# A change to a kernel

A Trainium2 kernel in raw Bass. Each change is traced through the code before it is run; then its result is given, and at the end why.

## The inputs

From the reference program:

~~~python
kernel_name = 'mk_pixart_seq_d4_seqx_r8_2205f4'
~~~

The reference program's inputs, by name, type and shape:

~~~text
x: float32 [32, 128, 128]
cond_1024: float32 [32, 128]
ctx_1024: float32 [32, 77, 128]
mask_BxS2_bf1: bool [32, 77]
mask_SxS_bk0: bool [128, 128]
L0_xcond_adaLN_W: float32 [128, 1152]
L0_xcond_adaLN_b: float32 [1152]
L0_xcond_norm1_w: float32 [128]
L0_xcond_qkv_W: float32 [128, 384]
L0_xcond_attn_out_W: float32 [128, 128]
L0_xcond_normc_w: float32 [128]
L0_xcond_cq_W: float32 [128, 128]
L0_xcond_ck_W: float32 [128, 128]
L0_xcond_cv_W: float32 [128, 128]
L0_xcond_co_W: float32 [128, 128]
L0_xcond_norm2_w: float32 [128]
L0_xcond_mlp_W1: float32 [128, 512]
L0_xcond_mlp_b1: float32 [512]
L0_xcond_mlp_W2: float32 [512, 128]
L0_xcond_mlp_b2: float32 [128]
L1_xcond_ln_gamma: float32 [128]
L1_xcond_ln_beta: float32 [128]
L1_xcond_Wq: float32 [128, 128]
L1_xcond_Wk: float32 [128, 128]
L1_xcond_Wv: float32 [128, 128]
L1_xcond_router_W: float32 [384, 3]
L1_xcond_router_b: float32 [3]
L1_xcond_e_w1: float32 [3, 384, 256]
L1_xcond_e_b1: float32 [3, 256]
L1_xcond_e_w2: float32 [3, 256, 128]
L1_xcond_e_b2: float32 [3, 128]
L1_xcond_gate_w1: float32 [384, 128]
L1_xcond_gate_b1: float32 [128]
L1_xcond_gate_w2: float32 [128, 128]
L1_xcond_gate_b2: float32 [128]
L1_xcond_out_w: float32 [128, 128]
L1_xcond_out_b: float32 [128]
L2_xcond_Wq: float32 [128, 128]
L2_xcond_bq: float32 [128]
L2_xcond_Wkv: float32 [128, 256]
L2_xcond_bkv: float32 [256]
L2_xcond_Wp: float32 [128, 128]
L2_xcond_bp: float32 [128]
L2_xcond_Wss_q: float32 [128, 256]
L2_xcond_bss_q: float32 [256]
L2_xcond_Wss_kv: float32 [128, 256]
L2_xcond_bss_kv: float32 [256]
L3_xcond_ln1_g: float32 [128]
L3_xcond_ln1_b: float32 [128]
L3_xcond_aff1_w: float32 [128, 256]
L3_xcond_aff1_b: float32 [256]
L3_xcond_ln2_g: float32 [128]
L3_xcond_ln2_b: float32 [128]
L3_xcond_aff2_w: float32 [128, 256]
L3_xcond_aff2_b: float32 [256]
L3_xcond_sa_qw: float32 [128, 128]
L3_xcond_sa_qb: float32 [128]
L3_xcond_sa_kw: float32 [128, 128]
L3_xcond_sa_kb: float32 [128]
L3_xcond_sa_vw: float32 [128, 128]
L3_xcond_sa_vb: float32 [128]
L3_xcond_sa_ow: float32 [128, 128]
L3_xcond_sa_ob: float32 [128]
L3_xcond_ca_qw: float32 [128, 128]
L3_xcond_ca_qb: float32 [128]
L3_xcond_ca_kw: float32 [128, 128]
L3_xcond_ca_kb: float32 [128]
L3_xcond_ca_vw: float32 [128, 128]
L3_xcond_ca_vb: float32 [128]
L3_xcond_ca_ow: float32 [128, 128]
L3_xcond_ca_ob: float32 [128]
L3_xcond_ffn_w1: float32 [128, 512]
L3_xcond_ffn_b1: float32 [512]
L3_xcond_ffn_w2: float32 [512, 128]
L3_xcond_ffn_b2: float32 [128]
~~~

## The kernel

This version passes the check below. Parts that the changes do not touch are left out, as marked.

~~~python
from contextlib import ExitStack
import numpy as np
import concourse.bass as bass
from concourse import mybir
F32 = mybir.dt.float32
F32R = mybir.dt.float32r
BF16 = mybir.dt.bfloat16
U8 = mybir.dt.uint8
U32 = mybir.dt.uint32
ALU = mybir.AluOpType
ACT = mybir.ActivationFunctionType
AX_X = mybir.AxisListType.X
B, S, D = 32, 128, 128
NH, HD = 16, 8
NG, NJ, TILE = 4, 4, 32
SK = 77
NE, RH, DFF = 3, 256, 512
EPS = 1e-5
HEAD_SCALE = float(HD) ** -0.5
L1_SCALE = float(D) ** -0.5
MASKED = -(2.0 ** 96)
QUAD = 4
PACKS = [
# ... lines 24 to 35 left out
    ("w_l3", [("l3_aff1", 2 * D), ("l3_aff1_b", 2), ("l3_aff2", 2 * D), ("l3_aff2_b", 2),
# ... lines 37 to 39 left out
              ("l3_w1", DFF), ("l3_b1", 4), ("l3_w2", 4 * D)]),
]
ROWS = ["l0_b2", "l2_ob", "l3s_ob", "l3c_ob", "l3_b2", "l1_ob", "l1_gb2", "l1_router_b"]
EARLY, LATE = ("w_ada", "w_l0", "w_mlp"), ("w_l2", "w_l3")
PACK_COLS = {p: sum(n for _, n in items) for p, items in PACKS}
NB = B // QUAD
NQ = 5 * NB
WAYS = 8
# ... lines 48 to 54 stand in the diff
    def wait_ge(self, sem, value):
        if value > self.met.get(id(sem), 0):
            self.engine.wait_ge(sem, value)
            self.met[id(sem)] = value
class Layer:
    def __init__(self, name, first, nk, mask):
        self.name, self.first, self.nk, self.mask = name, first, nk, mask
        self.rope = name == "l0"
        self.gated = name in ("l0", "l0c")
        self.wq, self.wk, self.wv, self.wo = (f"{name}_{s}" for s in "qkvo")
LAYERS = [Layer("l0", 0, S, "qk"), Layer("l0c", NB, SK, "kv"),
# ... lines 66 to 70 left out
        self.index, self.k, self.slot, self.kind, self.q, self.c = index, k, slot, kind, q, q % NB
# ... lines 72 to 76 left out
    for phase, (lo, hi) in enumerate(PHASES):
# ... lines 78 to 87 left out
    for i, (_, slot, kind, q) in enumerate(found):
# ... lines 89 to 92 left out
NORMS = norms()
NORM_OF = {(it.kind, it.q): it for it in NORMS}
# ... lines 95 to 106 left out
def expert_uses():
    uses = []
    for c in range(NC + 1):
        now, last = c < NC, c >= 1
        hidden = [("hid", c, k) for k in range(7)] if now else []
        uses += hidden[0:2]
        if last:
            uses += [("gate", c - 1, 0)]
        uses += hidden[2:4]
        if last:
            uses += [("mix", c - 1, 0)]
        uses += hidden[4:7]
# ... lines 119 to 133 stand in the diff
            return ctx.enter_context(nc.sbuf_tensor(name, shape, dt))
        def psum(name, shape):
            return ctx.enter_context(nc.psum_tensor(name, shape, F32))
        def sem(name):
            return ctx.enter_context(nc.semaphore(name))
        gates_hbm = nc.dram_tensor("gates_hbm", (3, B, D), F32, kind="Internal").ap()
        x = sb("x", [S, B, D])
        ctxT = sb("ctxT", [D, B, SK])
        normT = sb("normT", [D, B, S])
        packs = {p: sb("pack_" + p, [128, PACK_COLS[p]]) for p in ("const", "cond", "w_l1")}
        layers_w = sb("layers_w", [128, max(sum(PACK_COLS[p] for p in group) for group in (EARLY, LATE))])
        for group in (EARLY, LATE):
            at = 0
# ... lines 147 to 149 left out
        W = {}
        for p, items in PACKS:
            at = 0
# ... lines 153 to 158 left out
        R = {name: rows_bc[:, k, :] for k, name in enumerate(ROWS)}
# ... lines 160 to 177 left out
        g_bc = [shared[:, B * SK // 2 + i * QUAD * D:B * SK // 2 + (i + 1) * QUAD * D] for i in range(2)]
        xkn = [shared[:, i * QUAD * SK:(i + 1) * QUAD * SK] for i in range(3)]
        ctx_tok = [shared[:, 3 * QUAD * SK + i * QUAD * D:3 * QUAD * SK + (i + 1) * QUAD * D] for i in range(3)]
# ... lines 181 to 183 left out
        mv = [[sb(f"mv{f}{i}", [128, QUAD, 2]) for i in range(2)] for f in range(2)]
        logv = [sb(f"logv{f}", [128, QUAD]) for f in range(2)]
        rst = [[sb(f"rst{f}{i}", [128, QUAD]) for i in range(2)] for f in range(2)]
        xh = [sb(f"xh{f}", [128, QUAD, D]) for f in range(2)]
        hat = sb("hat", [128, QUAD * S])
        gated = [sb(f"gated{i}", [128, QUAD * D]) for i in range(2)]
# ... lines 190 to 193 left out
        VCOLS = QUAD * NH * TILE
# ... lines 195 to 204 left out
        scores = psum("scores", [128, NG, 512])
        row_scores = psum("row_scores", [128, 2, 512])
        turn_bank, av_bank = psum("turns", [128, 512]), psum("weighed", [128, 512])
        banks = [scores[:, j, :] for j in range(NG)] + [row_scores[:, j, :] for j in range(2)] + [turn_bank[:, :], av_bank[:, :]]
        nat_cols, attn_cols, max_cols = slice(0, 2 * S), slice(2 * S, 3 * S), slice(3 * S, 3 * S + S // 2)
        ld = {key: sem("ld_" + key) for key in ["mask_qk", "mask_kv", "ctx", "neg_row", "rows", "gate_rows"]
              + [p_ for p_, _ in PACKS] + [f"x{c}" for c in range(NB)]
              + [f"g{i}" for i in range(2)] + [f"ctx_tok{i}" for i in range(3)]}
        pack_of = {name: p_ for p_, items in PACKS for name, _ in items}
        stored, gates_stored = sem("stored"), sem("gates_stored")
        def L(name):
# ... lines 216 to 222 stand in the diff
        qr_done, v_done, qblk_done, kblk_r_done = sem("qr_done"), sem("v_done"), sem("qblk_done"), sem("kblk_r_done")
        rows_in, rows_done, max_done = sem("rows_in"), sem("rows_done"), sem("max_done")
        hi_done, lo_done, negm_turned, nblk_done = sem("hi_done"), sem("lo_done"), sem("negm_turned"), sem("nblk_done")
        scores_done, shifted, exp_done, av_done = sem("scores_done"), sem("shifted"), sem("exp_done"), sem("av_done")
        pair_done, nat_done, rden_done, attn_done = sem("pair_done"), sem("nat_done"), sem("rden_done"), sem("attn_done")
        attn_turned, attnT_done, wo_done, wo_read = sem("attn_turned"), sem("attnT_done"), sem("wo_done"), sem("wo_read")
        x_gated, x_biased, ffn_biased = sem("x_gated"), sem("x_biased"), sem("ffn_biased")
        mlp_in, mlp_act, mlp_out, mlp_read, mlp_delta, mlp_added = (
            sem("mlp_" + s) for s in ("in", "act", "out", "read", "delta", "added"))
        anchors_in, anchors_mm, anchors_done = sem("anchors_in"), sem("anchors_mm"), sem("anchors_done")
        a_stats, a_aggr, a_var, a_rstd, a_xhat, a_back, a_nx = (
            sem("a_" + s) for s in ("stats", "aggr", "var", "rstd", "xhat", "back", "nx"))
        a_proj, a_qkv, a_scores, a_max, a_exp, a_rden, a_pn, a_pturned, a_pT, a_ev_mm, a_ev = (
            sem("a_" + s) for s in ("proj", "qkv", "scores", "max", "exp", "rden", "pn", "pturned", "pT", "ev_mm", "ev"))
        a_logits, a_logged, a_rmax, a_rexp, a_rr, a_probs = (
            sem("a_" + s) for s in ("logits", "logged", "rmax", "rexp", "rr", "probs"))
        sig_c_done, silu_c_done = sem("sig_c_done"), sem("silu_c_done")
        mod_mm, mod_done, fold_in, fold_mm, fold_done = (sem("mod_mm"), sem("mod_done"), sem("fold_in"), sem("fold_mm"),
# ... lines 241 to 244 left out
        ffn_in, ffn_act, ffn_out, ffn_x = sem("ffn_in"), sem("ffn_act"), sem("ffn_out"), sem("ffn_x")
        l2mod = {n: sb(n + "_mod", [128, 2, B]) for n in MODS}
        l2A = {n: sb(n + "A", [128, B]) for n in MODS}
        l3B = {n: sb(n + "B", [128, B]) for n in ("l3_1", "l3_2")}
        silu_c, sig_c = sb("silu_c", [128, B]), sb("sig_c", [128, B])
        def affine(it):
            seqs = slice(it.c * QUAD, (it.c + 1) * QUAD)
            if it.kind in ("l0", "l0c", "l0m"):
                i = ("l0", "l0c", "l0m").index(it.kind)
                return l0A[i][:, seqs], l0mod[:, 3 * i, seqs], dve_setup, DVE_AT[f"l0A{i}"]
            if it.kind in ("l2k", "l2"):
                n = {"l2k": "l2k", "l2": "l2q"}[it.kind]
                return l2A[n][:, seqs], l2mod[n][:, 1, seqs], mod_done, 2 * len(MODS)
            n = {"l3s": "l3_1", "l3f": "l3_2"}[it.kind]
            return l2A[n][:, seqs], l3B[n][:, seqs], mod_done, 2 * len(MODS)
        def quad(t, c):
            return t[:, c * QUAD:(c + 1) * QUAD, :].rearrange("p b s -> p (b s)")
        def norm_source(it, s):
# ... lines 263 to 268 stand in the diff
            return xkn[it.c % 3] if it.kind == "l2k" else xn[it.q % 3]
        def by_seq(t):
            return t.rearrange("p (b s) -> p b s", b=QUAD)
        def kv_source(q):
            layer, c = layer_of(q), q % NB
            if layer.name in ("l0c", "l3c"):
                return quad(ctxT, c)
            return xkn[c % 3] if layer.name == "l2" else xn[q % 3]
        def x_after(q):
            return (x_gated if layer_of(q).gated else wo_read), q + 1
        def x_before(q):
            if q < NB:
                return ld[f"x{q}"], 16
            return (e_added, NC) if layer_of(q).name == "l2" else x_after(q - NB)
        def norm_source_ready(it):
# ... lines 284 to 291 stand in the diff
            return (rope_done, 2 * q + 2) if layer_of(q).rope else (k_done, q - NB + 1)
        mq, lift_q, neg_f, live_rows = (p[0][:, i, :] for i in range(4))
        gates, gate_rows = p[1][0:B, 0:3, :], p[1][0:B, 3:6, :]
        USES = expert_uses()
        USE_AT = {u: k for k, u in enumerate(USES)}
        E_FREED = {"hid": lambda c, k: (e_hid, 7 * c + k + 1), "mix": lambda c, i: (e_in, 2 * c + i + 1),
                   "gate": lambda c, i: (e_gz, c + 1)}
        def expert_bank(what, c, k):
            return banks[USE_AT[what, c, k] % 6]
        def expert_bank_freed(what, c, k):
            at = USE_AT[what, c, k]
            if at < 6:
                return a_probs, B
            before, c0, k0 = USES[at - 6]
            return E_FREED[before](c0, k0)
        half = lambda t, i: t[:, PAIR * i:PAIR * (i + 1), :]
        flat = lambda t: t.rearrange("p a b -> p (a b)")
        four = lambda i, k: p[i][:, NJ * k:NJ * (k + 1), :]
        e_sigs = [[half(four(0, k), i) for k in range(2)] for i in range(2)]
        e_gate_h = [half(four(0, 2), i) for i in range(2)]
        e_gates = [half(four(0, 3), i) for i in range(2)]
        e_gzs = [half(four(1, 0), i) for i in range(2)]
        e_deltas = [half(four(1, 1), i) for i in range(2)]
        e_mix_in = [flat(four(1, 2 + i)[:, 0:NE, :]) for i in range(2)]
        e_mix = [[qblk[h][:, i * S:(i + 1) * S] for i in range(2)] for h in range(2)]
        e_mixed_out = [half(by_seq(hat[:, :]), i) for i in range(2)]
        e_h = [[work[:, k, i * PAIR * S:(i + 1) * PAIR * S] for k in range(2 * NE)] for i in range(2)]
        mlp_h = [[work[:, 4 * i + f, :] for f in range(4)] for i in range(2)]
# ... lines 320 to 340 stand in the diff
            w.wait_ge(ld["cond"], 16)
            for c in range(9):
                mm = e.matmul(turn_bank[:, c * B:(c + 1) * B], W["l0_ada"][:, c * 128:(c + 1) * 128], condT,
                              start=True, stop=True)
            mm.then_inc(pe_setup, 1)
            for i in range(3):
                at = (3 * i + 2) * D
                mm = e.matmul(row_scores[0:B, 0, i * D:(i + 1) * D], condT, W["l0_ada"][:, at:at + D], start=True, stop=True)
            mm.then_inc(pe_setup, 1)
            w.wait_ge(ld["const"], 16)
# ... lines 351 to 353 left out
            e.matmul(av_bank[:, S:2 * S], live_rows, ident, start=True, stop=True).then_inc(pe_setup, 1)
# ... lines 355 to 416 left out
            def rows(n, h):
# ... lines 418 to 431 left out
                for i in range(2):
                    at = slice(TILE * (2 * h + i), TILE * (2 * h + i + 1))
# ... lines 434 to 447 left out
            def exact(n):
# ... lines 449 to 454 left out
                for g in range(NG):
                    at = slice(TILE * g, TILE * (g + 1))
# ... lines 457 to 460 left out
            def shift(n):
# ... lines 462 to 464 left out
                for g in range(NG):
                    at = slice(TILE * g, TILE * (g + 1))
# ... lines 467 to 470 left out
            def weigh(n):
# ... lines 472 to 475 left out
                w.wait_ge(pair_done, n)
                for g in range(NG):
                    i2, i1 = divmod(g, 2)
                    for j in range(NJ):
                        at = q % 2 * VCOLS + (s * NH + g * NJ + j) * TILE + (0 if i1 else 16)
# ... lines 481 to 483 left out
                mm.then_inc(av_done, 1)
            def turn_pair(n):
                w.wait_ge(pair_done, n + 1)
# ... lines 487 to 490 left out
                mm.then_inc(nat_done, 1)
            def turn_attn(n):
                w.wait_ge(attn_done, n + 1)
# ... lines 494 to 499 stand in the diff
                def scores_read(t):
                    qi, cl = divmod(t, QUAD)
                    if cl == 0 and qi + 2 in quads:
# ... lines 503 to 508 left out
                    if t in norm_at:
                        w.wait_ge(ln_scaled, norm_at[t].index + 1)
                    if cl == 2 and qi - 2 in quads:
                        w.wait_ge(wo_read, qi - 1)
# ... lines 513 to 519 left out
                for t in range(4 * lo - 16, 4 * hi + TAIL):
# ... lines 521 to 542 left out
                    w.wait_ge(exp_done, max(min(2 * t + 1, 8 * hi), 8 * lo))
# ... lines 544 to 550 left out
                        project_v(qi + 1)
                    if cl == 3 and qi + 3 in quads:
                        project_q(qi + 3)
                    if t in norm_at:
# ... lines 555 to 560 stand in the diff
                w.wait_ge(max_done, 8 * q)
# ... lines 562 to 584 stand in the diff
            for c in range(6):
                mm = e.matmul(banks[0][:, c * B:(c + 1) * B],
                              W["l1_w1"][:, 2 * NE * RH + c * 128:2 * NE * RH + (c + 1) * 128], condT,
                              start=True, stop=True)
            mm.then_inc(anchors_mm, 1)
            e.matmul(banks[1][:, 0:B], W["l1_gw1"][:, 2 * D:3 * D], condT, start=True, stop=True).then_inc(anchors_mm, 1)
            w.wait_ge(anchors_in, NE)
            e.matmul(banks[2][:, 0:NE * B], W["ones"], router_in, start=True, stop=True).then_inc(anchors_mm, 1)
            for k in range(6):
                mm = e.matmul(banks[3 + k // 4][:, k % 4 * D:(k % 4 + 1) * D], W["l1_w2T"][:, k * D:(k + 1) * D], W["l1_ow"],
                              start=True, stop=True)
            mm.then_inc(anchors_mm, 1)
            w.wait_ge(anchors_in, 2 * NE)
# ... lines 598 to 642 left out
            for what, c, k in USES:
                i = c % 2
                bank = expert_bank(what, c, k)
                freed, value = expert_bank_freed(what, c, k)
                if what == "hid":
# ... lines 648 to 650 left out
                    for part, src in ((0, nx), (1, ev)):
                        at = part * NE * RH + (k - 1) * 128
                        weight = W["l1_w1"][:, at:at + 128] if k else W["l1_gw1"][:, part * D:(part + 1) * D]
                        mm = e.matmul(bank[:, 0:cols], weight, src, start=(part == 0), stop=(part == 1))
                elif what == "mix":
                    w.wait_ge(freed, value)
# ... lines 657 to 662 left out
                else:
                    w.wait_ge(freed, value)
# ... lines 665 to 668 left out
            w.wait_ge(e_hid, 7 * NC)
            w.wait_ge(e_in, 2 * NC)
            w.wait_ge(e_gz, NC)
# ... lines 672 to 679 stand in the diff
                f = it.family
                w.wait_ge(*norm_source_ready(it))
                w.wait_ge(ln_stats[f], it.k)
                for s in range(QUAD):
                    mm = e.bn_stats(bn[f][0:it.n, s, :], norm_source(it, s))
                mm.then_inc(ln_bn[f], 1)
                w.wait_ge(ln_bn[f], it.k + 1)
                w.wait_ge(ln_xhat, BEFORE2[it.index] + 1)
                for s in range(QUAD):
                    mm = e.bn_aggr(mv[f][it.k % 2][0:it.n, s, :], bn[f][0:it.n, s, :])
                mm.then_inc(ln_stats[f], 1)
            w.wait_ge(ld["const"], 16)
            e.tensor_copy(ident_bf[:, :], ident).then_inc(dve_setup, 1)
            e.tensor_copy(ones_bf[:, :], W["ones"]).then_inc(dve_setup, 1)
            e.tensor_copy(select[:, :, :], W["slot_rows"].unsqueeze(2).to_broadcast([128, QUAD, S])).then_inc(dve_setup, 1)
            w.wait_ge(pe_setup, PE_AT["l0mod"])
            e.tensor_tensor(l0mod[:, :, :], turn_bank[:, 0:9 * B].rearrange("p (c b) -> p c b", c=9),
                            W["l0_ada_b"][:, 0:9].unsqueeze(2).to_broadcast([128, 9, B]), ALU.add).then_inc(dve_setup, 1)
# ... lines 698 to 739 left out
            def scale_normed(it):
                scale, _, ready, value = affine(it)
# ... lines 742 to 752 left out
            def rotate(q, which):
                live = 0 if which == 0 else 1
                dst = (q_of, k_of)[which][q % 3]
                proj, freed = ((proj_q, (qblk_done, 4 * (q - 3) + 4)), (proj_k, (scores_done, 4 * (q - 3) + 4)))[which]
# ... lines 757 to 763 left out
            def take_q(q):
# ... lines 765 to 772 left out
                else:
                    bias = W[layer.name + "_qb"]
# ... lines 775 to 795 left out
            def normalise(n, quads):
# ... lines 797 to 805 left out
                e.tensor_tensor(attn[i][:, :, :], nat[:, :, 0:HD], rden[i][:, :].unsqueeze(2).to_broadcast([128, NH, HD]),
                                ALU.mult).then_inc(attn_done, 1)
            def take_attn(n):
                q, s = divmod(n, QUAD)
                w.wait_ge(attn_turned, n + 1)
                w.wait_ge(wo_done, q - 1)
                e.tensor_copy(attnT[q % 2][:, s * S:(s + 1) * S], turn_bank[:, attn_cols]).then_inc(attnT_done, 1)
            def residual(q):
# ... lines 814 to 826 stand in the diff
                for t in range(4 * lo - 16, 4 * hi + TAIL):
                    qi, cl = divmod(t, QUAD)
                    if t - 3 in jobs:
                        normalise(t - 3, quads)
                    if t - 4 in jobs:
                        take_attn(t - 4)
                    if t + 5 in jobs:
                        row_max(t + 5, 0)
                    for family in range(2):
                        if (t, family) in STATS_AT[phase]:
                            take_stats(STATS_AT[phase][t, family])
                    if cl == 3 and qi + 1 in quads:
                        spread_max(qi + 1)
                    if t + 5 in jobs:
                        row_max(t + 5, 1)
                    if cl == 0 and qi + 2 in quads and layer_of(qi + 2).rope:
                        rotate(qi + 2, 1)
                    if cl == 1 and qi + 3 in quads and layer_of(qi + 3).name == "l3c":
                        take_x(qi + 3)
                    if cl == 2 and qi - 2 in quads:
                        residual(qi - 2)
                    if cl == 2 and qi + 1 in quads:
                        split_max(qi + 1)
                    if cl == 3 and qi + 3 in quads:
                        if layer_of(qi + 3).rope:
                            rotate(qi + 3, 0)
                        else:
# ... lines 854 to 871 stand in the diff
            for k in range(NE):
                e.tensor_scalar(router_in[:, k * B:(k + 1) * B], condT, W["l1_router"][:, 2 * NE + k:2 * NE + k + 1], None,
                                ALU.mult).then_inc(anchors_in, 1)
            for k in range(NE):
                e.tensor_scalar(b2_in[:, k, :], W["ones"], W["l1_b2"][:, k:k + 1], None, ALU.mult).then_inc(anchors_in, 1)
            w.wait_ge(anchors_mm, 2)
            e.tensor_tensor(g_anchor[:, 0, :], banks[1][:, 0:B], W["l1_gb1"].to_broadcast([128, B]),
                            ALU.add).then_inc(anchors_done, 1)
            w.wait_ge(anchors_mm, 3)
            e.tensor_tensor(r_anchor[:, :, :], banks[2][:, 0:NE * B].rearrange("p (r b) -> p r b", r=NE),
                            R["l1_router_b"][:, 0:NE].unsqueeze(2).to_broadcast([128, NE, B]), ALU.add).then_inc(anchors_done, 1)
            w.wait_ge(anchors_mm, 4)
            e.tensor_copy(W["l1_w2T"][:, 0:4 * D], banks[3]).then_inc(anchors_done, 1)
            e.tensor_copy(W["l1_w2T"][:, 4 * D:6 * D], banks[4][:, 0:2 * D]).then_inc(anchors_done, 1)
            w.wait_ge(anchors_mm, 5)
            e.tensor_tensor(b2_rows[:, :].rearrange("p (r d) -> p r d", r=NE),
                            banks[5][:, 0:NE * D].rearrange("p (r d) -> p r d", r=NE),
                            R["l1_ob"].unsqueeze(1).to_broadcast([128, NE, D]), ALU.add).then_inc(anchors_done, 1)
# ... lines 890 to 959 left out
            def expert_hidden(c, k):
# ... lines 961 to 968 left out
                for h in range(PAIR):
                    b = c * PAIR + h
                    done = e.scalar_tensor_tensor(dst[:, h * S:(h + 1) * S], bank[:, h * S:(h + 1) * S],
# ... lines 972 to 978 left out
            def expert_mix(c, h):
# ... lines 980 to 985 left out
                at = 2 * (2 * c + h)
                e.tensor_scalar(e_mix[h][0], e_mix_in[i][:, 0:D], probs[:, b, 0:1], None, ALU.mult).then_inc(e_step, 1)
                w.wait_ge(e_step, at + 1)
                e.scalar_tensor_tensor(e_mix[h][1], e_mix_in[i][:, D:2 * D], probs[:, b, 1:2], e_mix[h][0],
                                       ALU.mult, ALU.add).then_inc(e_step, 1)
                w.wait_ge(e_step, at + 2)
                w.wait_ge(e_delta, c - 1)
                e.scalar_tensor_tensor(e_mixed_out[i][:, h, :], e_mix_in[i][:, 2 * D:3 * D], probs[:, b, 2:3], e_mix[h][1],
                                       ALU.mult, ALU.add).then_inc(e_mixed, 1)
            for c in range(NC + 1):
# ... lines 996 to 1001 left out
                if c < NC:
                    for k in range(4, 7):
                        expert_hidden(c, k)
# ... lines 1005 to 1014 stand in the diff
            def root(it):
                f, i = it.family, it.k % 2
                w.wait_ge(ln_stats[f], it.k + 1)
                w.wait_ge(ln_rstd[f], it.k)
                w.wait_ge(pool_setup, 1)
                e.activation(logv[f][0:it.n, :], mv[f][i][0:it.n, :, 1], ACT.Ln, bias=eps_col[0:it.n, 0:1]).then_inc(ln_log[f], 1)
                w.wait_ge(ln_log[f], it.k + 1)
                w.wait_ge(ln_xhat, BEFORE2[it.index] + 1)
                e.activation(rst[f][i][0:it.n, :], logv[f][0:it.n, :], ACT.Exp, scale=-0.5).then_inc(ln_rstd[f], 1)
# ... lines 1024 to 1028 left out
            def take_k(q):
# ... lines 1030 to 1034 left out
                if layer.mask == "kv":
                    done = e.copy(k_of[q % 3][:, 0:cols], scores[:, 0, 0:cols])
                else:
                    done = e.activation(k_of[q % 3][:, 0:cols], scores[:, 0, 0:cols], ACT.Identity,
                                        bias=W[layer.name + "_kb"])
                done.then_inc(k_done, 1)
            def take_v(q):
                nk = layer_of(q).nk
                at = q % 2 * VCOLS + 16
# ... lines 1044 to 1048 left out
            def exponentiate(n, h):
# ... lines 1050 to 1052 left out
                w.wait_ge(av_done, n - 1)
                w.wait_ge(gates_stored, 16)
                e.activation(p[n % 2][0:nk, 8 * h:8 * h + 8, :],
                             scores[0:nk, 2 * h:2 * h + 2, :].rearrange("p g (j q) -> p (g j) q", j=NJ), ACT.Exp,
                             bias=hide, scale=HEAD_SCALE).then_inc(exp_done, 1)
            def take_pair(n):
                w.wait_ge(av_done, n + 1)
                w.wait_ge(nat_done, n - 1)
                e.copy(pair[n % 2][:, :, :], av_bank[:, 0:2 * S].rearrange("p (c s) -> p c s", c=2)).then_inc(pair_done, 1)
            def attention(phase):
                lo, hi = PHASES[phase]
                jobs, quads, norm_at = range(4 * lo, 4 * hi), range(lo, hi), NORM_AT[phase]
                for t in range(4 * lo - 16, 4 * hi + TAIL):
# ... lines 1066 to 1071 stand in the diff
                            exponentiate(t, h)
                    if cl == 0 and qi + 2 in quads and not layer_of(qi + 2).rope:
                        take_k(qi + 2)
                    if cl == 2 and qi + 1 in quads:
                        take_v(qi + 1)
                    if t - 1 in jobs:
                        take_pair(t - 1)
                    it = norm_at.get(t + 4)
                    if it and not it.family:
# ... lines 1081 to 1094 stand in the diff
                for b, k, ps, t in ways:
                    w.wait_ge(a_aggr, b + 1)
                    e.activation(a_small["a_lnv"][k][:, :], a_small["a_mv"][k][:, 1:2], ACT.Ln,
                                 bias=eps_col[:, 0:1]).then_inc(a_var, 1)
# ... lines 1099 to 1102 left out
                for b, k, ps, t in ways:
                    w.wait_ge(a_back, b + 1)
                    e.activation(normT[:, b, :], ps[:, 0:S], ACT.Identity, bias=W["l1_beta"],
# ... lines 1106 to 1113 left out
                for b, k, ps, t in ways:
                    w.wait_ge(a_rmax, b + 1)
                    e.activation(a_small["a_re"][k][:, :], a_small["a_lg"][k][:, :], ACT.Exp,
                                 bias=a_small["a_rm"][k][:, 0:1],
                                 accum_out=a_small["a_rsum"][k][:, :]).then_inc(a_rexp, 1)
            e.activation(sig_c[:, :], condT, ACT.Sigmoid).then_inc(sig_c_done, 1)
            def expert_sigmoid(c, k):
# ... lines 1121 to 1124 left out
                for h in range(PAIR):
                    b = c * PAIR + h
                    done = e.activation(e_sigs[i][k % 2][:, h, :], bank[:, h * S:(h + 1) * S], ACT.Sigmoid,
                                        bias=anchor[:, chunk, b:b + 1])
                done.then_inc(e_sig, 1)
# ... lines 1130 to 1137 left out
                    e.activation(e_gates[(c - 1) % 2], e_gzs[(c - 1) % 2], ACT.Sigmoid).then_inc(e_gate, 1)
                if c < NC:
                    for k in range(4, 7):
                        expert_sigmoid(c, k)
# ... lines 1142 to 1149 stand in the diff
                e.memset(v[:, :], 0.0).then_inc(pool_zeroed, 1)
            def place_ones(times):
                w.wait_ge(pool_zeroed, times)
                e.memset(v[:, 16:16 + 2 * VCOLS].rearrange("p (h c) -> p h c", c=TILE)[:, :, HD:HD + 1],
# ... lines 1154 to 1157 left out
            w.wait_ge(ld["const"], 16)
            def spread_q(n):
                q, s = divmod(n, QUAD)
                ready, value = q_ready(q)
                w.wait_ge(ready, value)
                w.wait_ge(scores_done, n - 1)
                e.tensor_tensor(qblk[n % 2][:, :].rearrange("p (j s) -> p j s", j=NJ),
                                q_of[q % 3][:, s * S:(s + 1) * S].unsqueeze(1).to_broadcast([128, NJ, S]),
                                W["own_head"].unsqueeze(2).to_broadcast([128, NJ, S]), ALU.mult).then_inc(qblk_done, 1)
            def spread_k(n):
# ... lines 1168 to 1172 left out
                e.tensor_tensor(kblk_r[n % 2][:, 0:NJ * nk].rearrange("p (j k) -> p j k", j=NJ),
                                k_of[q % 3][:, s * nk:(s + 1) * nk].unsqueeze(1).to_broadcast([128, NJ, nk]),
                                W["own_head"].unsqueeze(2).to_broadcast([128, NJ, nk]), ALU.mult).then_inc(kblk_r_done, 1)
            def add_rotated(q, which):
                dst = (q_of, k_of)[which][q % 3]
                w.wait_ge(rope_half, 4 * q + 2 * which + 2)
                e.tensor_tensor(dst, dst, rot[which][:, :], ALU.add).then_inc(rope_done, 1)
            def normalise_x(it):
# ... lines 1181 to 1190 stand in the diff
                w.wait_ge(ln_scaled, it.index + 1)
                if it.kind in ("l2k", "l2", "l0", "l0c", "l3s"):
                    w.wait_ge(proj_v, it.q - 2)
                    w.wait_ge(proj_q, it.q - 2)
                    w.wait_ge(proj_k, it.q - 2)
                e.tensor_tensor(by_seq(norm_target(it)), by_seq(hat[:, 0:it.cols]),
                                shift.unsqueeze(2).to_broadcast([128, QUAD, it.n]), ALU.add).then_inc(ln_done, 1)
            def add_rows(c, row, done):
                xs = x[:, c * QUAD:(c + 1) * QUAD, :]
                e.tensor_tensor(xs, xs, R[row].unsqueeze(1).to_broadcast([128, QUAD, D]), ALU.add).then_inc(done, 1)
            def add_gated(q):
                w.wait_ge(wo_read, q + 1)
                w.wait_ge(ln_xhat, NORM_OF[layer_of(q).name, q].index + 1)
                xs = quad(x, q % NB)
                e.tensor_tensor(xs, xs, gated[q % 2][:, :], ALU.add).then_inc(x_gated, 1)
            def attention(phase):
                lo, hi = PHASES[phase]
                jobs, quads, norm_at = range(4 * lo, 4 * hi), range(lo, hi), NORM_AT[phase]
                for t in range(4 * lo - 16, 4 * hi + TAIL):
                    qi, cl = divmod(t, QUAD)
                    if t + 1 in jobs:
                        spread_q(t + 1)
                    if t + 6 in jobs:
                        spread_k(t + 6)
                    if cl == 0 and qi + 2 in quads and layer_of(qi + 2).rope:
                        add_rotated(qi + 2, 0)
                    if cl == 1 and qi + 2 in quads and layer_of(qi + 2).rope:
                        add_rotated(qi + 2, 1)
                    if t - 1 in norm_at:
                        shift_normed(norm_at[t - 1])
                    if t + 1 in norm_at:
                        normalise_x(norm_at[t + 1])
                        if norm_at[t + 1].kind == "l3f":
                            w.wait_ge(ln_xhat, norm_at[t + 1].index + 1)
                            add_rows(norm_at[t + 1].c, "l3_b2", ffn_biased)
                    if cl == 1 and qi in quads and not layer_of(qi).gated:
                        layer = layer_of(qi)
                        w.wait_ge(fold_done, len(FOLDS))
                        if layer.name == "l3c":
                            w.wait_ge(raw_turned, qi % NB + 1)
                        else:
                            w.wait_ge(ln_xhat, NORM_OF[layer.name, qi].index + 1)
# ... lines 1233 to 1243 stand in the diff
                w.wait_ge(e_gate, c + 1)
                e.tensor_tensor(e_deltas[c % 2], e_mixed_out[c % 2], e_gates[c % 2], ALU.mult).then_inc(e_delta, 1)
                w.wait_ge(e_delta, c + 1)
                e.tensor_tensor(xs, xs, e_deltas[c % 2], ALU.add).then_inc(e_added, 1)
# ... lines 1248 to 1250 left out
            attention(1)
        def sync_program(e):
            w = Waits(e)
            e.dma_start(packs["const"][:, :], a["const"]).then_inc(ld["const"], 16)
            e.dma_start(x[:, 0:QUAD, :], a["x_tok"][:, 0:QUAD, :]).then_inc(ld["x0"], 16)
            e.dma_start(packs["cond"][:, :], a["cond"]).then_inc(ld["cond"], 16)
            e.dma_start(packs["w_ada"], a["w_ada"]).then_inc(ld["w_ada"], 16)
            e.dma_start(mask_qk[:, :], a["mask_qk"]).then_inc(ld["mask_qk"], 16)
            e.dma_start(mask_kv[:, :], a["mask_kv"]).then_inc(ld["mask_kv"], 16)
            e.dma_start(gate_rows, a["gate_rows"].unsqueeze(0).to_broadcast([B, 3, D])).then_inc(ld["gate_rows"], 16)
            for c in range(1, NB):
                seqs = slice(c * QUAD, (c + 1) * QUAD)
                e.dma_start(x[:, seqs, :], a["x_tok"][:, seqs, :]).then_inc(ld[f"x{c}"], 16)
                if c == 1:
                    e.dma_start(packs["w_l0"], a["w_l0"]).then_inc(ld["w_l0"], 16)
            e.dma_start(ctxT[:, :, :], a["ctxT"]).then_inc(ld["ctx"], 16)
# ... lines 1267 to 1269 left out
            for g in range(NG):
                e.dma_start(neg_row[TILE * g:TILE * g + 1, :, :], neg_bk_bf[:, :]).then_inc(ld["neg_row"], 16)
            e.dma_start(packs["w_mlp"], a["w_mlp"]).then_inc(ld["w_mlp"], 16)
# ... lines 1273 to 1284 stand in the diff
            for name in LATE:
                e.dma_start(packs[name], a[name]).then_inc(ld[name], 16)
            for c in range(NB):
                if c >= 3:
                    w.wait_ge(ln_xhat, NORM_OF["l2k", 2 * NB + c - 3].index + 1)
                seqs = slice(c * QUAD, (c + 1) * QUAD)
                e.dma_start(by_seq(ctx_tok[c % 3][0:SK, :]), a["ctx_tok"][:, seqs, :]).then_inc(ld[f"ctx_tok{c % 3}"], 16)
            for c in range(NB):
                seqs = slice(c * QUAD, (c + 1) * QUAD)
                w.wait_ge(ffn_x, c + 1)
# ... lines 1295 to 1298 left out
        def _(e):
            tensor_program(e)
        @block.vector
        def _(e):
            vector_program(e)
        @block.scalar
        def _(e):
            scalar_program(e)
        @block.gpsimd
        def _(e):
            pool_program(e)
        @block.sync
        def _(e):
# ... lines 1312 to 1336 left out
def kernel(**inputs):
# ... lines 1338 to 1359 left out
    w1 = z("L1", "e_w1").transpose(1, 0, 2).reshape(3 * D, NE * RH)
# ... lines 1361 to 1400 left out
~~~

## The check

Each version is built for the chip and then run in the instruction-level simulator with its race detector on. The run must end, and the outputs must be finite and agree with the reference within bounds. A version can fail by a data race, a semaphore race, a deadlock, NaN or inf, wrong values, a read of memory that it has not written, or a refusal by the build. The simulator fills memory that was never written with NaN and refuses most reads of bytes that still belong to an earlier tile. The race detector takes semaphore waits and drains, with what follows from them, as order. Queue order serves between TensorE's matmuls and transposes, except in the row-tile case below; on another engine it does not order a compute instruction's write after an earlier compute instruction's read, whatever the distance. It also counts as data races, when nothing orders them, two engines on one PSUM bank and 32-partition quadrant, reads included; two matmuls from different row tiles of one tiling mode into one bank and quadrant; and two Pool instructions in which different Q7 cores both read or both write the same 16 partitions, the cores being counted from each operand's start partition. A wait on an engine's compute instruction covers its earlier compute instructions. Most reads of SBUF or PSUM bytes last written under another tensor's name are refused, padding included.

## Change 1, to the kernel above

~~~diff
--- before.py
+++ after.py
@@ -48,7 +48,7 @@
 PAIR = 2
 NC = B // PAIR
 PHASES = [(0, 2 * NB), (2 * NB, NQ)]
-TAIL = 13
+TAIL = 2 * NB + 2
 class Waits:
     def __init__(self, engine):
         self.engine, self.met = engine, {}
@@ -119,15 +119,12 @@
         if last:
             uses += [("mix", c - 1, 1)]
     return uses
-def mlp_uses():
-    uses = [(0, f) for f in range(4)]
-    for c in range(NB):
-        if c + 1 < NB:
-            uses += [(c + 1, f) for f in range(4)]
-        uses.append((c, 4))
-    return uses
-MLP_USES = mlp_uses()
-MLP_AT = {u: k for k, u in enumerate(MLP_USES)}
+def gate_uses():
+    uses = [(4 * (q + 2) + 2, q // NB, q % NB) for q in range(2 * NB)]
+    uses += [(8 * NB + 2 * c + 3, 2, c) for c in range(NB)]
+    return sorted(uses)
+GATE_USES = gate_uses()
+GATE_AT = {(g, c): k for k, (_, g, c) in enumerate(GATE_USES)}
 def build(nc, a, out_x):
     with ExitStack() as ctx:
         def sb(name, shape, dt=F32):
@@ -216,7 +213,7 @@
             return ld[pack_of[name]]
         dve_setup, pe_setup, pool_setup, pool_zeroed = sem("dve_setup"), sem("pe_setup"), sem("pool_setup"), sem("pool_zeroed")
         ln_bn, ln_stats, ln_log, ln_rstd = ([sem(f"{s}{f}") for f in range(2)] for s in ("ln_bn", "ln_stats", "ln_log", "ln_rstd"))
-        ln_xhat, ln_turned, ln_scaled, ln_done = sem("ln_xhat"), sem("ln_turned"), sem("ln_scaled"), sem("ln_done")
+        ln_centred, ln_xhat, ln_turned, ln_scaled, ln_done = sem("ln_centred"), sem("ln_xhat"), sem("ln_turned"), sem("ln_scaled"), sem("ln_done")
         raw_turned, raw_done = sem("raw_turned"), sem("raw_done")
         proj_q, proj_k, proj_v = sem("proj_q"), sem("proj_k"), sem("proj_v")
         rope_half, rope_done, q_done, k_done = sem("rope_half"), sem("rope_done"), sem("q_done"), sem("k_done")
@@ -263,6 +260,8 @@
             if it.kind == "l2k":
                 return ctx_tok[it.c % 3][0:SK, s * D:(s + 1) * D]
             return x[:, it.c * QUAD + s, :]
+        def norm_sources(it):
+            return by_seq(ctx_tok[it.c % 3][0:SK, :]) if it.kind == "l2k" else x[:, it.c * QUAD:(it.c + 1) * QUAD, :]
         def norm_target(it):
             if it.kind in ("l0m", "l3f"):
                 return quad(normT, it.c)
@@ -284,8 +283,19 @@
             if it.kind == "l2k":
                 return ld[f"ctx_tok{it.c % 3}"], 16 * (it.c // 3 + 1)
             return x_after(it.q) if it.family else x_before(it.q)
-        def gate_ready(k):
-            return ld[f"g{k % 2}"], 16 * (k // 2 + 1)
+        def gate_ready(g, c):
+            return ld[f"g{GATE_AT[g, c] % 2}"], 16 * (GATE_AT[g, c] // 2 + 1)
+        def gate_of(g, c):
+            return g_bc[GATE_AT[g, c] % 2]
+        def gate_used(k):
+            _, g, c = GATE_USES[k]
+            return (mlp_delta, c + 1) if g == 2 else (wo_read, g * NB + c + 1)
+        def first_layer_at(t, hi):
+            c, rest = divmod(t - 4 * hi, 2)
+            return c if rest == 0 and 0 <= c < NB else None
+        def second_layer_at(t, hi):
+            c, rest = divmod(t - 4 * hi - 3, 2)
+            return c if rest == 0 and 0 <= c < NB else None
         def q_ready(q):
             return (rope_done, 2 * q + 1) if layer_of(q).rope else (q_done, q - NB + 1)
         def k_ready(q):
@@ -320,21 +330,15 @@
         h_anchor, g_anchor, r_anchor = (sb("h_anchor", [128, 6, B]), sb("g_anchor", [128, 1, B]),
                                         sb("r_anchor", [128, NE, B]))
         b2_rows = sb("b2_rows", [128, NE * D])
-        router_in, b2_in = p[0][:, 0, 0:NE * B], p[0][:, 1:1 + NE, :]
+        router_in, b2_in = p[0][:, NJ, 0:NE * B], p[0][:, NJ + 1:NJ + 1 + NE, :]
         fold_rows = [rot[0][:, k * D:(k + 1) * D] for k in range(len(FOLDS))]
         probs = sb("probs", [128, B, NE])
         a_buf = [four(w_ // 4, w_ % 4) for w_ in range(WAYS)]
         a_small = {name: [sb(f"{name}{w}", [128, n]) for w in range(WAYS)] for name, n in (
             ("a_stat", 6), ("a_mv", 2), ("a_lnv", 1), ("a_rst", 1), ("a_m", 1), ("a_den", 1), ("a_rd", 1),
             ("a_lg", NE), ("a_rm", 1), ("a_re", NE), ("a_rsum", 1), ("a_rrr", 1))}
-        def mlp_bank(c, f):
-            return banks[MLP_AT[c, f] % 8]
-        def mlp_bank_freed(c, f, act_done, freed):
-            at = MLP_AT[c, f]
-            if at < 8:
-                return act_done, 0
-            c0, f0 = MLP_USES[at - 8]
-            return (act_done, 4 * c0 + f0 + 1) if f0 < 4 else (freed, c0 + 1)
+        mlp_banks, mlp_out_bank = [scores[:, 2, :], scores[:, 3, :], row_scores[:, 0, :], row_scores[:, 1, :]], av_bank[:, :]
+        mlp_t = [flat(four(i, 0)) for i in range(2)]
         def tensor_program(e):
             w = Waits(e)
             w.wait_ge(ld["w_ada"], 16)
@@ -494,6 +498,26 @@
                 w.wait_ge(attnT_done, n)
                 e.transpose(turn_bank[:, attn_cols], attn[n % 2][:, :, :].rearrange("p h d -> p (h d)"),
                             ident).then_inc(attn_turned, 1)
+            def first_layer(phase, c, hi):
+                weight, in_done, act_done = (("l0_w1", mlp_in, mlp_act), ("l3_w1", ffn_in, ffn_act))[phase]
+                w.wait_ge(L(weight), 16)
+                w.wait_ge(max_done, 8 * hi)
+                w.wait_ge(exp_done, 8 * hi)
+                w.wait_ge(ln_done, NORM_OF[("l0m", "l3f")[phase], hi - NB + c].index + 1)
+                for f in range(4):
+                    w.wait_ge(act_done, 4 * (c - 1) + f + 1)
+                    e.matmul(mlp_banks[f], W[weight][:, f * 128:(f + 1) * 128], quad(normT, c), start=True,
+                             stop=True).then_inc(in_done, 1)
+            def second_layer(phase, c, hi):
+                weight, act_done, out_done, freed = (("l0_w2", mlp_act, mlp_out, mlp_read), ("l3_w2", ffn_act, ffn_out, ffn_x))[phase]
+                w.wait_ge(pair_done, 4 * hi)
+                w.wait_ge(freed, c)
+                w.wait_ge(act_done, 4 * c + 4)
+                for s in range(QUAD):
+                    for k in range(4):
+                        mm = e.matmul(mlp_out_bank[:, s * D:(s + 1) * D], mlp_h[c % 2][k][:, s * S:(s + 1) * S],
+                                      W[weight][:, k * D:(k + 1) * D], start=(k == 0), stop=(k == 3))
+                mm.then_inc(out_done, 1)
             def attention(phase):
                 lo, hi = PHASES[phase]
                 jobs, quads, norm_at = range(4 * lo, 4 * hi), range(lo, hi), NORM_AT[phase]
@@ -555,6 +579,10 @@
                         turn_normed(norm_at[t])
                     if t - 1 in jobs:
                         weigh(t - 1)
+                    if first_layer_at(t, hi) is not None:
+                        first_layer(phase, first_layer_at(t, hi), hi)
+                    if second_layer_at(t, hi) is not None:
+                        second_layer(phase, second_layer_at(t, hi), hi)
             def banks_after_attention(phase):
                 q = PHASES[phase][1]
                 w.wait_ge(exp_done, 8 * q)
@@ -562,23 +590,8 @@
                 w.wait_ge(attnT_done, 4 * q)
                 w.wait_ge(ln_done, A_NORMS if phase == 0 else len(NORMS))
                 w.wait_ge(wo_read, q)
-            def mlp(w1, w2, in_done, act_done, out_done, freed):
-                w.wait_ge(L(w1), 16)
-                for c, f in MLP_USES:
-                    w.wait_ge(*mlp_bank_freed(c, f, act_done, freed))
-                    if f < 4:
-                        e.matmul(mlp_bank(c, f), W[w1][:, f * 128:(f + 1) * 128], quad(normT, c), start=True,
-                                 stop=True).then_inc(in_done, 1)
-                        continue
-                    w.wait_ge(act_done, 4 * c + 4)
-                    for s in range(QUAD):
-                        for k in range(4):
-                            mm = e.matmul(mlp_bank(c, 4)[:, s * D:(s + 1) * D], mlp_h[c % 2][k][:, s * S:(s + 1) * S],
-                                          W[w2][:, k * D:(k + 1) * D], start=(k == 0), stop=(k == 3))
-                    mm.then_inc(out_done, 1)
             attention(0)
             banks_after_attention(0)
-            mlp("l0_w1", "l0_w2", mlp_in, mlp_act, mlp_out, mlp_read)
             w.wait_ge(mlp_act, 4 * NB)
             w.wait_ge(mlp_read, NB)
             w.wait_ge(L("l1_q"), 16)
@@ -672,8 +685,6 @@
             w.wait_ge(fold_done, len(FOLDS))
             w.wait_ge(e_added, NC)
             attention(1)
-            banks_after_attention(1)
-            mlp("l3_w1", "l3_w2", ffn_in, ffn_act, ffn_out, ffn_x)
         def vector_program(e):
             w = Waits(e)
             def take_stats(it):
@@ -814,13 +825,28 @@
                 layer, c = layer_of(q), q % NB
                 w.wait_ge(wo_done, q + 1)
                 if layer.gated:
-                    w.wait_ge(*gate_ready(q))
+                    w.wait_ge(*gate_ready(q // NB, c))
                     w.wait_ge(x_gated, q - 1)
-                    done = e.tensor_tensor(gated[q % 2][:, :], scores[:, 1, :], g_bc[q % 2], ALU.mult)
+                    done = e.tensor_tensor(gated[q % 2][:, :], scores[:, 1, :], gate_of(q // NB, c), ALU.mult)
                 else:
                     w.wait_ge(x_biased, q - 2 * NB + 1)
                     done = e.tensor_tensor(quad(x, c), scores[:, 1, :], quad(x, c), ALU.add)
                 done.then_inc(wo_read, 1)
+            def gated_perceptron(c, hi):
+                t = mlp_t[c % 2]
+                w.wait_ge(mlp_out, c + 1)
+                w.wait_ge(av_done, 4 * hi)
+                w.wait_ge(mlp_added, c - 1)
+                w.wait_ge(ld["rows"], 16)
+                e.tensor_tensor(by_seq(t), by_seq(mlp_out_bank), R["l0_b2"].unsqueeze(1).to_broadcast([128, QUAD, D]),
+                                ALU.add).then_inc(mlp_read, 1)
+                w.wait_ge(mlp_read, c + 1)
+                w.wait_ge(*gate_ready(2, c))
+                e.tensor_tensor(t, t, gate_of(2, c), ALU.mult).then_inc(mlp_delta, 1)
+            def perceptron(c):
+                w.wait_ge(ffn_out, c + 1)
+                w.wait_ge(ffn_biased, c + 1)
+                e.tensor_tensor(quad(x, c), mlp_out_bank, quad(x, c), ALU.add).then_inc(ffn_x, 1)
             def attention(phase):
                 lo, hi = PHASES[phase]
                 jobs, quads, norm_at = range(4 * lo, 4 * hi), range(lo, hi), NORM_AT[phase]
@@ -854,18 +880,12 @@
                             take_q(qi + 3)
                     if t in norm_at:
                         scale_normed(norm_at[t])
+                    c = second_layer_at(t, hi)
+                    if c is not None and phase == 0:
+                        gated_perceptron(c, hi)
+                    elif c is not None:
+                        perceptron(c)
             attention(0)
-            for c in range(NB):
-                t = gated[c % 2]
-                w.wait_ge(mlp_out, c + 1)
-                w.wait_ge(x_gated, 2 * NB)
-                w.wait_ge(mlp_added, c - 1)
-                w.wait_ge(ld["rows"], 16)
-                e.tensor_tensor(by_seq(t[:, :]), by_seq(mlp_bank(c, 4)), R["l0_b2"].unsqueeze(1).to_broadcast([128, QUAD, D]),
-                                ALU.add).then_inc(mlp_read, 1)
-                w.wait_ge(mlp_read, c + 1)
-                w.wait_ge(*gate_ready(2 * NB + c))
-                e.tensor_tensor(t[:, :], t[:, :], g_bc[c % 2], ALU.mult).then_inc(mlp_delta, 1)
             w.wait_ge(anchors_mm, 1)
             e.tensor_tensor(h_anchor[:, :, :], banks[0][:, 0:6 * B].rearrange("p (c b) -> p c b", c=6),
                             W["l1_b1"][:, 0:6].unsqueeze(2).to_broadcast([128, 6, B]), ALU.add).then_inc(anchors_done, 1)
@@ -1005,10 +1025,6 @@
                 if c >= 1:
                     expert_mix(c - 1, 1)
             attention(1)
-            for c in range(NB):
-                w.wait_ge(ffn_out, c + 1)
-                w.wait_ge(ffn_biased, c + 1)
-                e.tensor_tensor(quad(x, c), mlp_bank(c, 4), quad(x, c), ALU.add).then_inc(ffn_x, 1)
         def scalar_program(e):
             w = Waits(e)
             e.preload_act_table_set("natural_log_exp_and_others")
@@ -1066,6 +1082,8 @@
                     qi, cl = divmod(t, QUAD)
                     it = norm_at.get(t + 1)
                     if it and it.family:
+                        if t > 4 * hi:
+                            e.preload_act_table_set("natural_log_exp_and_others")
                         root(it)
                     for h in range(2):
                         if t in jobs:
@@ -1081,14 +1099,17 @@
                         root(it)
                     if cl == 1 and qi + 2 in quads:
                         round_q(qi + 2)
-            def mlp_hidden(c, func, bias, in_done, out_done, act_done):
+                    if first_layer_at(t, hi) is not None:
+                        mlp_hidden(phase, first_layer_at(t, hi), hi)
+            def mlp_hidden(phase, c, hi):
+                func, bias, in_done, out_done, act_done = (
+                    (ACT.Gelu_apprx_tanh, "l0_b1", mlp_in, mlp_out, mlp_act), (ACT.Gelu, "l3_b1", ffn_in, ffn_out, ffn_act))[phase]
+                w.wait_ge(scores_done, 4 * hi)
                 for f in range(4):
                     w.wait_ge(in_done, 4 * c + f + 1)
                     w.wait_ge(out_done, c - 1)
-                    e.activation(mlp_h[c % 2][f], mlp_bank(c, f), func, bias=W[bias][:, f:f + 1]).then_inc(act_done, 1)
+                    e.activation(mlp_h[c % 2][f], mlp_banks[f], func, bias=W[bias][:, f:f + 1]).then_inc(act_done, 1)
             attention(0)
-            for c in range(NB):
-                mlp_hidden(c, ACT.Gelu_apprx_tanh, "l0_b1", mlp_in, mlp_out, mlp_act)
             e.preload_act_table_set("natural_log_exp_and_others")
             for v0 in range(0, B, WAYS):
                 ways = [(b, b - v0, banks[b - v0], a_buf[b - v0]) for b in range(v0, v0 + WAYS)]
@@ -1142,8 +1163,6 @@
             e.preload_act_table_set("natural_log_exp_and_others")
             w.wait_ge(e_added, NC)
             attention(1)
-            for c in range(NB):
-                mlp_hidden(c, ACT.Gelu, "l3_b1", ffn_in, ffn_out, ffn_act)
         def pool_program(e):
             w = Waits(e)
             def prepare_values():
@@ -1181,10 +1200,12 @@
                 f, i = it.family, it.k % 2
                 w.wait_ge(ln_rstd[f], it.k + 1)
                 w.wait_ge(ln_turned, BEFORE[it.index] + 1)
-                for s in range(QUAD):
-                    done = e.tensor_scalar(xh[f][0:it.n, s, :], norm_source(it, s), mv[f][i][0:it.n, s, 0:1],
-                                           rst[f][i][0:it.n, s:s + 1], ALU.subtract, ALU.mult)
-                done.then_inc(ln_xhat, 1)
+                hat_x = xh[f][0:it.n, :, :]
+                e.tensor_tensor(hat_x, norm_sources(it), mv[f][i][0:it.n, :, 0:1].to_broadcast([it.n, QUAD, D]),
+                                ALU.subtract).then_inc(ln_centred, 1)
+                w.wait_ge(ln_centred, it.index + 1)
+                e.tensor_tensor(hat_x, hat_x, rst[f][i][0:it.n, :].unsqueeze(2).to_broadcast([it.n, QUAD, D]),
+                                ALU.mult).then_inc(ln_xhat, 1)
             def shift_normed(it):
                 _, shift, ready, value = affine(it)
                 w.wait_ge(ready, value)
@@ -1233,11 +1254,13 @@
                         add_rows(qi % NB, layer.name + "_ob", x_biased)
                     if cl == 3 and qi - 2 in quads and layer_of(qi - 2).gated:
                         add_gated(qi - 2)
-            attention(0)
-            for c in range(NB):
+                    if phase == 0 and second_layer_at(t, hi) is not None:
+                        add_perceptron(second_layer_at(t, hi))
+            def add_perceptron(c):
                 w.wait_ge(mlp_delta, c + 1)
                 xs = quad(x, c)
-                e.tensor_tensor(xs, xs, gated[c % 2][:, :], ALU.add).then_inc(mlp_added, 1)
+                e.tensor_tensor(xs, xs, mlp_t[c % 2], ALU.add).then_inc(mlp_added, 1)
+            attention(0)
             for c in range(NC):
                 xs = x[:, c * PAIR:(c + 1) * PAIR, :]
                 w.wait_ge(e_mixed, 2 * c + 2)
@@ -1273,12 +1296,9 @@
             e.dma_start(rows_bc[:, :, :], a["rows"].unsqueeze(0).to_broadcast([128, len(ROWS), D])).then_inc(ld["rows"], 16)
             e.dma_start(packs["w_l1"][:, :], a["w_l1"]).then_inc(ld["w_l1"], 16)
             w.wait_ge(gates_stored, 16)
-            for k in range(3 * NB):
-                g, c = divmod(k, NB)
-                if 2 <= k < 2 * NB + 2:
-                    w.wait_ge(wo_read, k - 1)
-                elif k >= 2 * NB + 2:
-                    w.wait_ge(mlp_delta, k - 2 * NB - 1)
+            for k, (_, g, c) in enumerate(GATE_USES):
+                if k >= 2:
+                    w.wait_ge(*gate_used(k - 2))
                 e.dma_start(by_seq(g_bc[k % 2]), gates_hbm[g, c * QUAD:(c + 1) * QUAD, :].unsqueeze(0).to_broadcast(
                     [128, QUAD, D])).then_inc(ld[f"g{k % 2}"], 16)
             w.wait_ge(mlp_delta, NB)
~~~

### Trace

1. Hunks in order, with NB=8, NQ=40 and hi=16 or 40.
- `TAIL` goes from 13 to 18.
- `mlp_uses` gives way to `gate_uses`/`GATE_AT`.
- `ln_centred` is a new semaphore.
- `norm_sources`, `gate_ready(g, c)`, `gate_of`, `gate_used`, `first_layer_at` and `second_layer_at` are added.
- `router_in`/`b2_in` move to `p[0]` rows 4 to 7. `mlp_banks` are scores 2, 3 and row_scores 0, 1. The output bank is `av_bank`. `mlp_t` is rows 0 to 3 of `p[0]` and `p[1]`.
- Tensor: both perceptron layers run inside the attention tail.
- Vector: `gated_perceptron`/`perceptron` move into the tail.
- Scalar: `mlp_hidden` moves into the tail, with a table preload before late roots.
- Pool: normalisation becomes two `tensor_tensor`; `add_perceptron` moves into the tail.
- Sync: gate loads follow `GATE_USES`.

2. Trip ranges. `first_layer_at` is non-None at t=4hi, 4hi+2, ..., 4hi+14 for c=0..7. `second_layer_at` is non-None at 4hi+3, ..., 4hi+17. The loop ends at 4hi+17, so all eight quads run. The old loop ended at 4hi+12 and shifted every norm by then, so the last norm sits at or before 4hi+11.

3. Gate order. Attention uses fall at 4(q+2)+2: q=13 at 62, q=14 at 66, q=15 at 70. Perceptron uses fall at 67, 69, 71 and on. The sort gives k=14 for q14, 15 for mlp0, 16 for mlp1, 17 for q15, 18 for mlp2. Vector performs residual(14) at t=66, mlp0 at 67, mlp1 at 69, residual(15) at 70: the same order. Load 17 waits `mlp_delta` ≥1 (t=67) and load 19 waits `wo_read` ≥16. Each refill follows the read of its slot, and that read followed the full 16 of the previous load. One semaphore therefore never has two loads in flight, which the Trainium skill's DMA page warns about.

4. Is there a cycle in the first layer? Tensor at t=64 waits `max_done` and `exp_done` 128. Scalar's exponentiate(63) waits only `av_done` ≥62, met by weigh(61) at Tensor t=62. first_layer(c) waits `act_done` 4(c-1)+f+1, from Scalar two slots earlier. Scalar's `mlp_hidden(c)` waits `out_done` ≥c-1, from second_layer(c-2) at t=4hi+2c-1, queued before first_layer(c) at 4hi+2c. Trips 0, 4 and 7 all advance.

5. Could Pool's block on `mlp_delta` starve Tensor? At t=67 Pool first does add_gated(14), then add_perceptron(0). That needs Vector t=67 and Tensor t=67, which need Pool only up to earlier slots. At the end, x_gated for q=15 comes at t=71 ahead of add_perceptron(2), and the last shift is at or before t=76, while first_layer(7) is at 78. No cycle appears.

6. PSUM. Banks scores 2, 3 were read by the exponentials (`exp_done` 8hi) and row_scores by the maxima (`max_done` 8hi). Both waits precede the first matmul, which also orders it after the row-tiled score matmuls. Reuse waits on `act_done`. `av_bank` was read last by take_pair(4hi-1), and second_layer waits `pair_done` 4hi, then `freed` ≥c. Residuals still due at 4hi+2 and 4hi+6 use scores 1, which is not taken. The bank that `turn_normed` writes is in omitted lines. `scores_read` waits `ln_scaled`, so a score bank is likely, but the printed lines do not name it. If it were 2 or 3, a conflict would follow. Nothing printed says so.

7. SBUF for hidden values. `mlp_h` is in `work`. Scalar waits `scores_done` 4hi, which follows every score matmul; the blocks made from the q and k buffers preceded those. The allocation of `work` is left out. Slot reuse c over c-2 is closed by `w.wait_ge(out_done, c - 1)`.

8. `mlp_t`. gated_perceptron waits `av_done` 4hi, so Tensor has finished reading `p`. The in-place multiply waits `mlp_read` c+1. Overwriting for c waits `mlp_added` ≥c-1, which covers Pool's read for c-2. All 128 partitions and 512 columns are written before they are read.

9. Does `router_in` collide? Pool may still be reading `mlp_t[0]` (rows 0 to 3) when Vector writes anchors. The new rows 4 and 5 to 7 are disjoint, and `av_done` 4hi has been seen. 96 columns fit in 128. Later `a_buf[1]` covers these rows, but Vector waits `anchors_mm` 5, after the matmuls on both inputs.

10. `a_buf[0]` and `a_buf[4]` equal `mlp_t[0]` and `mlp_t[1]`. Pool reads `mlp_t[0]` for c=6 and `mlp_t[1]` for c=7, so the first overwrites need `mlp_added` 7 and 8. The routines that write `a_buf` are omitted. They must wait on `mlp_added` for x, with a value not visible. A per-quad wait would leave a race, and a wait for NB closes it. This stays open and earns no finding.

11. Pool normalisation. The subtract reads `x` or `ctx_tok` as [n,4,128] and `mv` broadcast from [n,4,1]. The multiply reads `rst` broadcast. All operands are SBUF and start at partition 0, so each Q7 core keeps its own partitions. `w.wait_ge(ln_centred, it.index + 1)` orders the in-place second step. `ln_xhat` sits on the second step and covers the first, so the users of `mv`, `rst`, `x` and `ctx_tok` that wait on it stay protected. The arithmetic is the same: subtract, then multiply.

12. `x` writes. add_perceptron(c) follows the l0m norm's read through `ln_xhat`, `ln_done`, `mlp_in`, `mlp_out` and `mlp_delta`. In phase 1, perceptron(c) waits `ffn_biased` c+1, itself after `ln_xhat`. Quad 7 has residual(39) at 4hi+6 and perceptron(7) at 4hi+17, tied by that chain.

13. Activation tables. Family-1 roots at t>4hi get a preload of the Ln/Exp set, and the roots before t=4hi precede the first Gelu. A family-0 root has no preload, but the back end loads before an activation that needs it, by the Trainium skill's ScalarE page, so values are not at stake.

14. Removed waits. Vector's `x_gated` ≥2·NB guarded reuse of `gated`, which the perceptron no longer touches. The removed `banks_after_attention(1)` guarded banks now guarded by the waits of step 6. `mlp_act` 32 and `mlp_read` 8 still precede the anchors. Late weights still wait `mlp_delta` 8, after both layers. `add_perceptron` and `mlp_hidden` are defined before `attention(0)` is called.

15. Weighing. No printed line shows a failure. The riskiest new access is `mlp_t` inside `p`, closed inside the tail by `av_done` 4hi and `mlp_added`, with its later reuse as `a_buf` unseen. Next is the bank of the turned norm. Either would be a data race. The forecast is a pass.

Verdict before the run: it passes the check (chance of passing: 77 in 100).

### Result

The version passed the check. It also gave the right result on a Trainium2 chip.

## Why change 1 passed

A near version failed with a data race:

~~~text
RaceCondition: Single-core race (core 0)
WRITE(p0) without proper synchronization with prior op READ(p0) which is Pool instruction #247, but this WRITE is only synchronized with Pool instructions through #246.
Prior Instruction I-17667 :  PL TensorTensor wait:S[mlp_delta]>=7 out=[dt.float32@x_set+3072:[[4096, 128], [1, 512]]] in=[dt.float32@x_set+3072:[[4096, 128], [1, 512]], dt.float32@p0_set:[[2048, 128], [1, 512]]] op=AluOpType.add  update:S[mlp_added]++1
[cut]
~~~

From that version to this one:

~~~diff
--- before.py
+++ after.py
@@ -331,5 +331,5 @@
                                         sb("r_anchor", [128, NE, B]))
         b2_rows = sb("b2_rows", [128, NE * D])
-        router_in, b2_in = p[0][:, 0, 0:NE * B], p[0][:, 1:1 + NE, :]
+        router_in, b2_in = p[0][:, NJ, 0:NE * B], p[0][:, NJ + 1:NJ + 1 + NE, :]
         fold_rows = [rot[0][:, k * D:(k + 1) * D] for k in range(len(FOLDS))]
         probs = sb("probs", [128, B, NE])
~~~

The weakest place is where the tail's perceptron buffers meet the anchors. `mlp_t` takes rows 0 to 3 of `p[0]`, columns 0 to 511. After `attention(0)` Vector writes `router_in` and `b2_in` with no wait of its own on Pool's last reads. Its last `w.wait_ge(mlp_added, c - 1)`, at c=7, asks for 6, so it covers Pool's adds for c=0 to 5. The add for c=6 also reads `mlp_t[0]`.

`p[0][:, NJ, 0:NE * B], p[0][:, NJ + 1:NJ + 1 + NE, :]` puts the anchors in columns 512 to 607 and 640 to 1023, disjoint from that read.

The near version put them in rows 0 and 1 to 3. Its message names the add for c=6: `S[mlp_delta]>=7`, `x_set+3072` (6 × 512) and `p0_set` over 512 columns, with the write ordered only through the Pool instruction before it. The message does not name the writer; likely it is Vector's `router_in` write, since this line alone differs.

Before change 1 the perceptron used `gated`, so the old rows were harmless. The rule, from the message and the check: a write needs a semaphore path from every earlier read of the same bytes on another engine.

The trace in hindsight. The forecast was right. Step 9 decided it: it set Pool's possible late read of `mlp_t[0]` in rows 0 to 3 against the new rows 4 and 5 to 7, the exact pair the near version broke. Step 4 is false in "waits only `av_done` ≥62": `exponentiate` also has `w.wait_ge(gates_stored, 16)`, and lines of it are left out. The conclusion stands, since the run ended. Step 6 rested on left-out lines for the turned norm's bank, step 7 for `work`, step 10 for the waits before `a_buf` is written. The pass settles these for the simulator's detector: no race was found there. Step 10's counts of 7 and 8 recount correctly.

To carry over. When a change moves a late phase's scratch into a shared buffer, list what the next phase writes there, and compare those columns with the last reads on the other engine that the final waited value does not cover; here the wait for 6 left the adds for c=6 and 7 open.
